# A change to a kernel

A Trainium2 kernel in Tile for eight cores. Each change is traced through the code before it is run; then its result is given, and at the end why.

## The inputs

From the reference program:

~~~python
kernel_name = 'mk_conv_seq_d2_conv_nhwc512_r2_66afb5'
~~~

The reference program's inputs, by name, type and shape, before any split over the cores:

~~~text
x: bfloat16 [2, 32, 32, 256]
L0_conv_gamma: bfloat16 [256]
L0_conv_beta: bfloat16 [256]
L0_conv_wq: bfloat16 [256, 256]
L0_conv_bq: bfloat16 [256]
L0_conv_wk: bfloat16 [256, 256]
L0_conv_bk: bfloat16 [256]
L0_conv_wv: bfloat16 [256, 256]
L0_conv_bv: bfloat16 [256]
L0_conv_wp: bfloat16 [256, 256]
L0_conv_bp: bfloat16 [256]
L1_conv_gn_gamma: bfloat16 [256]
L1_conv_gn_beta: bfloat16 [256]
L1_conv_wq: bfloat16 [256, 256]
L1_conv_bq: bfloat16 [256]
L1_conv_wk: bfloat16 [256, 256]
L1_conv_bk: bfloat16 [256]
L1_conv_wv: bfloat16 [256, 256]
L1_conv_bv: bfloat16 [256]
L1_conv_wo: bfloat16 [256, 256]
L1_conv_bo: bfloat16 [256]
~~~

## The kernel

This version passes the check below.

~~~python
import numpy as np
import concourse.bass as bass
import concourse.tile as tile
from concourse import mybir
from concourse.libnrt import (
    PhysicalAddress,
    get_dma_mask_from_physical,
    logical_to_physical_core_id,
)
from concourse.masks import make_identity
BF = mybir.dt.bfloat16
F32 = mybir.dt.float32
ACTF = mybir.ActivationFunctionType
OP = mybir.AluOpType
ENG = mybir.EngineType
AX = mybir.AxisListType
N = 1024
C = 256
NQ = 256
P = 128
SCALE = 1.0 / 16.0
def input_shard_spec():
    return {"x": ("core_a", None, None, None)}
def _peer(arm, rank):
    phys = logical_to_physical_core_id(
        arm.logical - arm.logical % 8 + rank, arm.node_id_4, trn_type="TRN2"
    )
    pa = PhysicalAddress.from_phys(phys)
    return pa, get_dma_mask_from_physical(arm.pa.phys, phys)
def kernel(tc: tile.TileContext, ins: dict, outs: list) -> None:
    nc = tc.nc
    x = ins["x"].rearrange("b h w c -> (b h w) c")
    out = outs[0].rearrange("b h w c -> (b h w) c")
    W = [
        {k: ins[f"L0_conv_{k}"] for k in ("gamma", "beta", "bq", "bv", "bp", "wq", "wk", "wv", "wp")},
        {
            "gamma": ins["L1_conv_gn_gamma"], "beta": ins["L1_conv_gn_beta"],
            "bq": ins["L1_conv_bq"], "bv": ins["L1_conv_bv"], "bp": ins["L1_conv_bo"],
            "wq": ins["L1_conv_wq"], "wk": ins["L1_conv_wk"], "wv": ins["L1_conv_wv"],
            "wp": ins["L1_conv_wo"],
        },
    ]
    EPS = [1e-5, 1e-6]
    VEC = ("gamma", "beta", "bq", "bv", "bp")
    GA, BE, BQ, BV, BP = range(5)
    with (
        tc.sbuf_pool(name="sb", bufs=1) as sb,
        tc.psum_pool(name="ps", bufs=6) as ps,
        tc.psum_pool(name="pm", bufs=2) as pm,
        tc.manual_schedule(),
    ):
        def pt(name, shape, dtype=F32):
            return ps.tile(list(shape), dtype, name=name, tag="b")
        def mt(name, shape, dtype=F32):
            return pm.tile(list(shape), dtype, name=name, tag="m")
        def mm(o, l, r, start, stop, skip=False):
            nc.tensor.matmul(o, l, r, start=start, stop=stop, skip_group_check=skip)
        def warm(o, n):
            for _ in range(n):
                mm(o, ones[:, 0:P], ones[:, 0:o.shape[-1]], True, True)
        xp = sb.tile([P, 8, C + 4], BF, name="xp")
        xs = xp[:, :, 2:C + 2]
        xr = x.rearrange("(j p) c -> p j c", p=P)
        w = [{k: sb.tile([P, 2, C], BF, name=f"{k}{L}") for k in ("wq", "wk", "wv", "wp")} for L in range(2)]
        vrow = [sb.tile([5, C], BF, name=f"vrow{L}") for L in range(2)]
        ident = sb.tile([P, P], BF, name="ident")
        identf = sb.tile([P, P], F32, name="identf")
        gm = sb.tile([P, P], F32, name="gm_sb")
        gmN = sb.tile([P, P], F32, name="gmN")
        ones = sb.tile([P, 512], BF, name="ones")
        def loadw(eng, L, k):
            eng.dma_start(out=w[L][k][:], in_=W[L][k].rearrange("(h p) d -> p h d", p=P))
        nc.vector.memset(ident[:], 0.0)
        nc.vector.memset(ones[:], 1.0)
        nc.vector.memset(gm[:], 0.125)
        nc.scalar.preload_act_table_set("natural_log_exp_and_others")
        nc.vector.memset(xp[:, :, 1:2], 1.0)
        nc.vector.memset(xp[:, :, C + 2:C + 3], 1.0)
        for q in range(4):
            nc.sync.dma_start(out=xs[:, 2 * q:2 * q + 2, :], in_=xr[:, 2 * q:2 * q + 2, :])
        loadw(nc.sync, 0, "wk")
        loadw(nc.sync, 0, "wq")
        for i in (BV,):
            nc.sync.dma_start(out=vrow[0][i:i + 1, :], in_=W[0][VEC[i]][None, :])
        for k in ("wv", "wp"):
            loadw(nc.sync, 0, k)
        for k in ("wk", "wq", "wv", "wp"):
            loadw(nc.sync, 1, k)
        for i, k in enumerate(VEC):
            nc.sync.dma_start(out=vrow[1][i:i + 1, :], in_=W[1][k][None, :])
        tpid = nc.tensor.partition_id() % 4
        make_identity(nc, ident[:], nomemset=True)
        for i in (GA, BE, BQ, BP):
            nc.gpsimd.dma_start(out=vrow[0][i:i + 1, :], in_=W[0][VEC[i]][None, :])
        gm3 = gm[:].rearrange("p (b i) -> p b i", i=8)
        nc.gpsimd.affine_select(out=gm3, in_=gm3, compare_op=OP.is_ge, fill=0.0, base=0,
                                pattern=[[-8, 16], [0, 8]], channel_multiplier=1)
        nc.gpsimd.affine_select(out=gm3, in_=gm3, compare_op=OP.is_ge, fill=0.0, base=7,
                                pattern=[[8, 16], [0, 8]], channel_multiplier=-1)
        nc.vector.tensor_copy(identf[:], ident[:])
        nc.vector.tensor_scalar(out=gmN[:], in0=gm[:], scalar1=1.0 / N, scalar2=None, op0=OP.mult)
        kT = [sb.tile([P, 2, 2, P], BF, name=f"kT{k}") for k in range(4)]
        vX = [sb.tile([P, 2, C], BF, name=f"vX{k}") for k in range(4)]
        sS = sb.tile([P, 9, 4], F32, name="sS")
        nc.vector.memset(sS[:, 8, 0:4:2], 0.0)
        nc.vector.memset(sS[:, 8, 1:4:2], EPS[1] * N)
        gat = sb.tile([P, 8, 2, C], BF, name="gat")
        own = sb.tile([P, 2, C], BF, name="own")
        wqk = [sb.tile([P, 2, C], BF, name=f"wqk{L}") for L in range(2)]
        wvpa = [sb.tile([P, 2, C], BF, name=f"wvpa{L}") for L in range(2)]
        rq = [sb.tile([P, 2], F32, name=f"rq{L}") for L in range(2)]
        vcol = [sb.tile([P, 2, 5], F32, name=f"vcol{L}") for L in range(2)]
        vcolb = [sb.tile([P, 2, 5], BF, name=f"vcolb{L}") for L in range(2)]
        wkT, wqT, wvT = [None, None], [None, None], [None, None]
        def evac(eng, dst, src):
            if eng is nc.scalar:
                nc.scalar.copy(dst, src)
            else:
                eng.tensor_copy(dst, src)
        def wtrans(L, k):
            p = pt(f"p{k}T{L}", (P, 2, C), BF)
            for dh in range(2):
                for ch in range(2):
                    nc.tensor.transpose(p[:, dh, ch * P:(ch + 1) * P], w[L][k][:, ch, dh * P:(dh + 1) * P], ident[:])
            return p
        def wevac(L, k, p, eng):
            t = sb.tile([P, 2, C], BF, name=f"{k}T{L}")
            evac(eng, t[:], p[:])
            return t
        def wkevac(L, p, eng):
            t = sb.tile([P, 2, C], BF, name=f"wkT{L}")
            if eng is nc.scalar:
                nc.scalar.activation(t[:], p[:], ACTF.Copy, scale=SCALE)
            else:
                eng.tensor_scalar(out=t[:], in0=p[:], scalar1=SCALE, scalar2=None, op0=OP.mult)
            return t
        def rowscale(dst, src, col, eng):
            if eng is nc.scalar:
                nc.scalar.activation(dst, src, ACTF.Identity, scale=col)
            else:
                eng.tensor_scalar(out=dst, in0=src, scalar1=col, scalar2=None, op0=OP.mult)
        def vecs(L, p, start):
            for h in range(2):
                mm(p[:, 5 * h:5 * h + 5], vrow[L][:, h * P:(h + 1) * P], ident[0:5, 0:5], start and h == 0, True, True)
        def vecs2(L, p):
            v = p.rearrange("p (h v) -> p h v", v=5)
            nc.vector.tensor_copy(vcolb[L][:], v)
            nc.vector.tensor_copy(vcol[L][:], v)
        def qb1(L, p):
            for dh in range(2):
                for ch in range(2):
                    mm(p[:, dh:dh + 1], w[L]["wq"][:, ch, dh * P:(dh + 1) * P], vcolb[L][:, ch, BE:BE + 1],
                       False, ch == 1, True)
        def qb2(L, p):
            t = sb.tile([P, 2], BF, name=f"tq{L}")
            nc.vector.tensor_tensor(out=t[:], in0=p, in1=vcol[L][:, :, BQ], op=OP.add)
            return t
        def qb3(L, p, t):
            for ch in range(2):
                for dh in range(2):
                    mm(p[:, ch:ch + 1], wkT[L][:, dh, ch * P:(ch + 1) * P], t[:, dh:dh + 1], False, dh == 1, True)
        def wprod(lT, r, name):
            p = [pt(f"{name}{ch}", (P, C)) for ch in range(2)]
            for ch in range(2):
                for dh in range(2):
                    mm(p[ch][:], lT[:, dh, ch * P:(ch + 1) * P], r[:, dh, :], dh == 0, dh == 1)
            return p
        def wprod1(lT, r, name, alloc=pt):
            p = alloc(name, (P, 2, C))
            for ch in range(2):
                for dh in range(2):
                    mm(p[:, ch, :], lT[:, dh, ch * P:(ch + 1) * P], r[:, dh, :], ch == 0 and dh == 0, dh == 1, True)
            return p
        def xnorm(L, t, xm):
            xn = sb.tile([P, 2, NQ], BF, name=f"xn{L}")
            for h in range(2):
                nc.vector.tensor_scalar(out=xn[:, h, :], in0=xm(h), scalar1=t["mu"][:, h:h + 1],
                                        scalar2=t["rstd"][:, h:h + 1], op0=OP.subtract, op1=OP.mult)
            return xn
        def acols(L, t):
            t["a"] = sb.tile([P, 2], F32, name=f"a{L}")
            t["ra"] = sb.tile([P, 2], F32, name=f"rqa{L}")
            nc.vector.tensor_mul(t["a"][:], t["rstd"][:], vcol[L][:, :, GA])
            nc.vector.tensor_tensor(out=t["ra"][:], in0=rq[L][:], in1=t["a"][:], op=OP.mult)
        def q_mm(L, xn, qt):
            pq = [pt(f"pq{L}{qt}{eh}", (P, P)) for eh in range(2)]
            for eh in (1, 0):
                for h in range(2):
                    mm(pq[eh][:], wqk[L][:, h, eh * P:(eh + 1) * P], xn[:, h, qt * P:(qt + 1) * P], h == 0, h == 1)
            return pq
        def q_ev(L, t, pq, qt):
            qT = sb.tile([P, 2, P], BF, name=f"qT{L}{qt}")
            nc.scalar.activation(qT[:, 1, :], pq[1][:], ACTF.Identity, bias=t["ra"][:, 1:2], scale=t["a"][:, 1:2])
            nc.vector.tensor_scalar(out=qT[:, 0, :], in0=pq[0][:], scalar1=rq[L][:, 0:1],
                                    scalar2=t["a"][:, 0:1], op0=OP.add, op1=OP.mult)
            return qT
        def tvec(L, bb, p):
            for dh in range(2):
                for ch in range(2):
                    mm(p[:, dh:dh + 1], w[L]["wv"][:, ch, dh * P:(dh + 1) * P], bb[:, ch:ch + 1],
                       ch == 0 and dh == 0, ch == 1, True)
            return p
        def tvec2(L, p):
            tv = sb.tile([P, 2], BF, name=f"tv{L}")
            nc.vector.tensor_tensor(out=tv[:], in0=p[:, 0:2], in1=vcol[L][:, :, BV], op=OP.add)
            return tv
        class Att:
            def __init__(s, L, qT, chunks):
                s.L, s.qT, s.chunks = L, qT, chunks
                s.S, s.pPT, s.nmax = {}, {}, [0, 0]
                s.Pm = [sb.tile([P, 8, P], BF, name=f"P{L}{qt}") for qt in range(2)]
                s.PT = [sb.tile([P, 8, P], BF, name=f"PT{L}{qt}") for qt in range(2)]
                s.l = [sb.tile([P, 2], F32, name=f"l{L}{qt}") for qt in range(2)]
                s.nb = [sb.tile([P, 4], F32, name=f"nb{L}{qt}") for qt in range(2)]
            def score(s, qt, g, parts=1):
                t = s.S[qt, g] = pt(f"S{s.L}{qt}{g}", (P, 512))
                first = True
                wd = 512 // parts
                for k in range(parts):
                    for h in range(2):
                        for (c0, cw, rhs) in s.chunks[g]:
                            lo, hi = max(c0, k * wd), min(c0 + cw, (k + 1) * wd)
                            if lo < hi:
                                mm(t[:, lo:hi], s.qT[qt][:, h, :], rhs(h, lo - c0, hi - c0), first, h == 1, True)
                                first = False
            def rowmax(s, qt, g, parts=1):
                wd = 512 // parts
                for k in range(parts):
                    i = s.nmax[qt]
                    s.nmax[qt] += 1
                    nc.vector.reduce_max(s.nb[qt][:, i:i + 1], s.S[qt, g][:, k * wd:(k + 1) * wd], axis=AX.X)
            def halfmax(s, qt, g):
                nc.vector.reduce_max(s.nb[qt][:, g:g + 1], s.S[qt, g][:], axis=AX.X, negate=True)
            def negmax(s, qt):
                nb = s.nb[qt]
                nc.vector.reduce_max(nb[:, 3:4], nb[:, 0:s.nmax[qt]], axis=AX.X, negate=True)
            def exp(s, qt, g):
                nc.scalar.activation(s.Pm[qt][:, 4 * g:4 * g + 4, :], s.S[qt, g][:].rearrange("p (k n) -> p k n", n=P),
                                     ACTF.Exp, bias=s.nb[qt][:, 3:4] if s.L == 0 else s.nb[qt][:, g:g + 1],
                                     accum_out=s.l[qt][:, g:g + 1])
            def trans(s, qt, lo, hi):
                p = s.pPT[qt, lo] = pt(f"pPT{s.L}{qt}{lo}", (P, hi - lo, P), BF)
                for i in range(lo, hi):
                    nc.tensor.transpose(p[:, i - lo, :], s.Pm[qt][:, i, :], ident[:])
            def trans2(s, qt, lo, hi, eng):
                evac(eng, s.PT[qt][:, lo:hi, :], s.pPT[qt, lo][:])
        xT = sb.tile([P, 2, N], BF, name="xT")
        pw = mt("warm0", (P, 512))
        warm(pw[:], 1)
        groups = [list(range(8))]
        shared = [t[:] for t in kT[1:] + vX[1:]] + [sS[:], gat[:]]
        with tc.collective(replica_groups=groups, shared_outs=shared, sems=9) as cc:
            sA, sB, sX = cc.sems[0:3]
            sG = (cc.sems[3:6], cc.sems[6:9])
            gpid = nc.gpsimd.partition_id() % 4
            pG = [pt(f"pG{h}", (P, P + 1)) for h in range(2)]
            def gram(j, h):
                mm(pG[h][:], xs[:, j, h * P:(h + 1) * P], xp[:, j, 1 + h * (P + 1):(h + 1) * (P + 1) + 1], j == 0, j == 7)
            warm(pw[:, 0:P], 1)
            for jp in range(4):
                for h in range(2):
                    for j in (2 * jp, 2 * jp + 1):
                        gram(j, h)
            pk = wtrans(0, "wk")
            pq_ = wtrans(0, "wq")
            mv = sb.tile([P, 2, 2], F32, name="mv")
            jk = sb.tile([P, P], F32, name="jk")
            for h in range(2):
                nc.vector.tensor_tensor_reduce(out=jk[:], in0=pG[h][:, 1 - h:P + 1 - h], in1=identf[:], scale=1.0, scalar=EPS[0] * N,
                                               op0=OP.mult, op1=OP.add, accum_out=mv[:, h, 1:2])
                nc.vector.tensor_copy(mv[:, h, 0:1], pG[h][:, h * P:h * P + 1])
            wkT[0] = wkevac(0, pk, nc.scalar)
            wqT[0] = wevac(0, "wq", pq_, nc.scalar)
            pg0 = mt("pg0", (P, 4))
            mm(pg0[:], gmN[:], mv[:].rearrange("p h s -> p (h s)"), True, True)
            pxo = [pt(f"pxo{h}", (P, 2, P), BF) for h in range(2)]
            for h in range(2):
                for jj in range(2):
                    nc.tensor.transpose(pxo[h][:, jj, :],
                                        xs[:, bass.ds(tpid * 2 + jj, 1), h * P:(h + 1) * P].rearrange("p o c -> p (o c)"),
                                        ident[:])
            n0 = {n: sb.tile([P, 2], F32, name=f"{n}0") for n in ("nv", "lv", "rstd")}
            mu0 = sb.tile([P, 2], F32, name="mu0")
            n0["mu"] = mu0[:]
            for h in range(2):
                nc.vector.tensor_scalar(out=n0["nv"][:, h:h + 1], in0=pg0[:, 2 * h:2 * h + 1],
                                        scalar1=pg0[:, 2 * h:2 * h + 1], scalar2=pg0[:, 2 * h + 1:2 * h + 2],
                                        op0=OP.mult, op1=OP.subtract)
            nc.scalar.activation(n0["lv"][:], n0["nv"][:], ACTF.Ln, scale=-1.0)
            nc.scalar.activation(n0["rstd"][:], n0["lv"][:], ACTF.Exp, scale=-0.5)
            pxT = {}
            def xtrans(g, h, alloc=pt):
                p = pxT[g, h] = alloc(f"pxT{g}{h}", (P, 4, P), BF)
                for i in range(4):
                    nc.tensor.transpose(p[:, i, :], xs[:, 4 * g + i, h * P:(h + 1) * P], ident[:])
            def xtev(g, h, eng):
                evac(eng, xT[:, h, g * 512:(g + 1) * 512], pxT[g, h][:].rearrange("p i n -> p (i n)"))
            xtrans(0, 0)
            nc.vector.tensor_copy(mu0[:], pg0[:, 0:4:2])
            vq0 = mt("vq0", (P, 16))
            vecs(0, vq0[:, 0:10], True)
            vecs2(0, vq0[:, 0:10])
            xtev(0, 0, nc.vector)
            pwqk = wprod(wqT[0], wkT[0], "pwqk0")
            qb1(0, vq0[:, 10:12])
            for h in range(2):
                rowscale(wqk[0][:, h, :], pwqk[h][:], vcol[0][:, h, GA:GA + 1], nc.scalar)
            xn = sb.tile([P, 2, NQ], BF, name="xn0")
            def xn0(h):
                nc.vector.tensor_scalar(out=xn[:, h, :], in0=pxo[h][:].rearrange("p t n -> p (t n)"),
                                        scalar1=mu0[:, h:h + 1], scalar2=n0["rstd"][:, h:h + 1],
                                        op0=OP.subtract, op1=OP.mult)
            xn0(0)
            tq = qb2(0, vq0[:, 10:12])
            xn0(1)
            xtrans(0, 1)
            xtrans(1, 0)
            qb3(0, vq0[:, 12:14], tq)
            n0["a"] = sb.tile([P, 2], F32, name="a0")
            n0["ra"] = sb.tile([P, 2], F32, name="rqa0")
            ma0 = sb.tile([P, 2], F32, name="ma0")
            bb0 = sb.tile([P, 2], BF, name="bb0")
            nc.vector.tensor_mul(n0["a"][:], n0["rstd"][:], vcol[0][:, :, GA])
            nc.vector.tensor_copy(rq[0][:], vq0[:, 12:14])
            nc.vector.tensor_tensor(out=ma0[:], in0=n0["mu"], in1=n0["a"][:], op=OP.mult)
            nc.vector.tensor_tensor(out=n0["ra"][:], in0=rq[0][:], in1=n0["a"][:], op=OP.mult)
            xtev(0, 1, nc.scalar)
            pqs = [q_mm(0, xn, qt) for qt in range(2)]
            xtrans(1, 1, mt)
            qT0 = [None, None]
            qT0[0] = q_ev(0, n0, pqs[0], 0)
            xtev(1, 0, nc.scalar)
            xtev(1, 1, nc.vector)
            qT0[1] = q_ev(0, n0, pqs[1], 1)
            nc.vector.tensor_tensor(out=bb0[:], in0=vcol[0][:, :, BE], in1=ma0[:], op=OP.subtract)
            xoT = sb.tile([P, 2, NQ], BF, name="xoT")
            nc.gpsimd.tensor_copy(xoT[:], xT[:, :, bass.ds(gpid * NQ, NQ)])
            A = Att(0, qT0, [[(0, 512, (lambda h, lo, hi, g=g: xT[:, h, g * 512 + lo:g * 512 + hi]))] for g in range(2)])
            A.score(0, 0, 2)
            A.rowmax(0, 0)
            A.score(0, 1)
            p = wtrans(0, "wv")
            wvT[0] = wevac(0, "wv", p, nc.scalar)
            A.score(1, 0)
            A.rowmax(0, 1)
            A.negmax(0)
            A.score(1, 1)
            A.exp(0, 0)
            A.rowmax(1, 0)
            A.rowmax(1, 1)
            A.exp(0, 1)
            A.negmax(1)
            A.exp(1, 0)
            A.exp(1, 1)
            pwv = wprod1(wvT[0], w[0]["wp"], "pwvp0", mt)
            for h in range(2):
                rowscale(wvpa[0][:, h, :], pwv[:, h, :], n0["a"][:, h:h + 1], nc.scalar)
            ptc0 = mt("ptc0", (P, 4))
            ptv0 = tvec(0, bb0, ptc0)
            zT0 = sb.tile([P, 2, 2, P], BF, name="zT0")
            po, rlb = [None] * 2, [None] * 2
            sq = sb.tile([P, P], BF, name="sq")
            sqv = sb.tile([P, P], BF, name="sqv")
            pxt = {}
            def pv_0(qt, lo, hi):
                if lo == 0:
                    po[qt] = pt(f"po0{qt}", (P, 2, P))
                for kt in range(lo, hi):
                    for h in range(2):
                        mm(po[qt][:, h, :], xs[:, kt, h * P:(h + 1) * P], A.PT[qt][:, kt, :],
                           kt == 0 and h == 0, kt == 7, True)
            rl0 = [sb.tile([P, 1], F32, name=f"rl0{qt}") for qt in range(2)]
            dg = [sb.tile([P, P], BF, name=f"dg{qt}") for qt in range(2)]
            def rl_recip(qt):
                ls = sb.tile([P, 1], F32, name=f"ls0{qt}")
                nc.vector.tensor_tensor(out=ls[:], in0=A.l[qt][:, 0:1], in1=A.l[qt][:, 1:2], op=OP.add)
                nc.vector.reciprocal(rl0[qt][:], ls[:])
            def rl_diag(qt):
                nc.vector.tensor_scalar(out=dg[qt][:], in0=ident[:], scalar1=rl0[qt][:], scalar2=None, op0=OP.mult)
            def rl_bcast(qt):
                prl = pt(f"prl{qt}", (P, P))
                mm(prl[:], ones[:, 0:P], dg[qt][:], True, True)
                rlb[qt] = sb.tile([P, P], F32, name=f"rlb{qt}")
                nc.scalar.copy(rlb[qt][:], prl[:])
            def z0(qt):
                nc.vector.tensor_tensor(out=zT0[:, qt, :, :], in0=po[qt][:],
                                        in1=rlb[qt][:, None, :].to_broadcast([P, 2, P]), op=OP.mult)
            def keys(qt):
                for eh in (1, 0):
                    pxt[qt, eh] = pt(f"pxt{qt}{eh}", (P, P))
                mm(pxt[qt, 1][:], ident[:], xoT[:, 1, qt * P:(qt + 1) * P], True, False)
                for eh in (1, 0):
                    for h in range(2):
                        mm(pxt[qt, eh][:], wvpa[0][:, h, eh * P:(eh + 1) * P], zT0[:, qt, h, :],
                           eh == 0 and h == 0, h == 1)
            def keys2(qt):
                k = kT[0][:, qt, :, :]
                nc.scalar.activation(k[:, 1, :], pxt[qt, 1][:], ACTF.Identity, bias=cc0[:, 1:2],
                                     accum_out=sS[:, qt, 2:3])
                nc.vector.scalar_tensor_tensor(out=k[:, 0, :], in0=pxt[qt, 0][:], scalar=cc0[:, 0:1],
                                               in1=xoT[:, 0, qt * P:(qt + 1) * P],
                                               op0=OP.add, op1=OP.add, accum_out=sS[:, qt, 0:1])
                nc.scalar.activation(sq[:], pxt[qt, 1][:], ACTF.Square, bias=cc0[:, 1:2], accum_out=sS[:, qt, 3:4])
                nc.vector.tensor_tensor_reduce(out=sqv[:], in0=k[:, 0, :], in1=k[:, 0, :], scale=1.0, scalar=0.0,
                                               op0=OP.mult, op1=OP.add, accum_out=sS[:, qt, 1:2])
            A.trans(0, 0, 4)
            A.trans2(0, 0, 4, nc.vector)
            tv0 = tvec2(0, ptv0)
            A.trans(0, 4, 8)
            A.trans2(0, 4, 8, nc.vector)
            for eh in range(2):
                for dh in range(2):
                    mm(ptc0[:, 2 + eh:3 + eh], w[0]["wp"][:, dh, eh * P:(eh + 1) * P], tv0[:, dh:dh + 1], False, dh == 1, True)
            pv_0(0, 0, 4)
            rl_recip(0)
            rl_diag(0)
            A.trans(1, 0, 4)
            A.trans2(1, 0, 4, nc.vector)
            pv_0(0, 4, 6)
            cc0 = sb.tile([P, 2], F32, name="cc0")
            rl_recip(1)
            A.trans(1, 4, 8)
            A.trans2(1, 4, 8, nc.vector)
            rl_diag(1)
            pv_0(0, 6, 8)
            rl_bcast(0)
            pv_0(1, 0, 4)
            nc.vector.tensor_tensor(out=cc0[:], in0=ptc0[:, 2:4], in1=vcol[0][:, :, BP], op=OP.add)
            z0(0)
            pv_0(1, 4, 6)
            rl_bcast(1)
            pv_0(1, 6, 8)
            keys(0)
            z0(1)
            keys2(0)
            keys(1)
            keys2(1)
            pk = wtrans(1, "wk")
            pq_ = wtrans(1, "wq")
            wkT[1] = wkevac(1, pk, nc.scalar)
            wqT[1] = wevac(1, "wq", pq_, nc.vector)
            pm1 = mt("pm1", (P, 16))
            vecs(1, pm1[:, 0:10], True)
            pwvT = wtrans(1, "wv")
            vecs2(1, pm1[:, 0:10])
            wvT[1] = wevac(1, "wv", pwvT, nc.vector)
            px1 = pt("px1", (P, 2, C), BF)
            for qt in range(2):
                for h in range(2):
                    nc.tensor.transpose(px1[:, qt, h * P:(h + 1) * P], kT[0][:, qt, h, :], ident[:])
            x1n = sb.tile([P, 2, C], BF, name="x1n")
            evac(nc.vector, x1n[:], px1[:])
            qb1(1, pm1[:, 10:12])
            tq = qb2(1, pm1[:, 10:12])
            def xfer(m, src, dst, pa, sem):
                return bass.RemoteDMATransfer(dma_engine_mask=m, src=src,
                                              dst=bass.Dst(dst, rid=pa.rid, pnc=pa.pnc, write_sem=sem.sem))
            def send(arm, src, dsts, sems):
                for k, sub in ((2, 0x00FF), (3, 0xFF00), (1, 0xFFFF)):
                    pa, mask = _peer(arm, (arm.logical % 8) ^ k)
                    assert mask & sub == sub
                    cc.remote_dma_fused([xfer(sub, src, dsts(k), pa, sems(k))])
            for arm in tc.SwitchCoreId([ENG.Pool], n=128):
                send(arm, sS[:, 0:2, :], lambda k: sS[:, 2 * k:2 * k + 2, :], lambda k: sB)
                send(arm, kT[0][:], lambda k: kT[k][:], lambda k: sA)
            cc.wait_inc(sB, 32, acquire=[sS[:, 2:8, :]])
            pg1 = mt("pg1", (P, 36))
            mm(pg1[:], gmN[:], sS[:].rearrange("p k s -> p (k s)"), True, True)
            pwqk = wprod1(wqT[1], wkT[1], "pwqk1")
            qb3(1, pm1[:, 12:14], tq)
            pwvp1 = wprod(wvT[1], w[1]["wp"], "pwvp1")
            warm(mt("warm4", (P, 512))[:], 2)
            pgs1 = sb.tile([P, 4], F32, name="pgs1")
            nc.vector.reduce_sum(pgs1[:], pg1[:].rearrange("p (k s) -> p s k", s=4), axis=AX.X)
            n1 = {n: sb.tile([P, 2], F32, name=f"{n}1") for n in ("m2", "nv", "lv", "rstd")}
            n1["mu"] = pgs1[:, 0:4:2]
            nc.vector.tensor_tensor(out=n1["m2"][:], in0=n1["mu"], in1=n1["mu"], op=OP.mult)
            nc.vector.tensor_tensor(out=n1["nv"][:], in0=pgs1[:, 1:4:2], in1=n1["m2"][:], op=OP.subtract)
            nc.scalar.activation(n1["lv"][:], n1["nv"][:], ACTF.Ln)
            nc.scalar.activation(n1["rstd"][:], n1["lv"][:], ACTF.Exp, scale=-0.5)
            rowscale(wqk[1][:, 0, :], pwqk[:, 0, :], vcol[1][:, 0, GA:GA + 1], nc.scalar)
            rowscale(wqk[1][:, 1, :], pwqk[:, 1, :], vcol[1][:, 1, GA:GA + 1], nc.scalar)
            nc.vector.tensor_copy(rq[1][:], pm1[:, 12:14])
            n1["a"] = sb.tile([P, 2], F32, name="a1")
            nc.vector.tensor_mul(n1["a"][:], n1["rstd"][:], vcol[1][:, :, GA])
            xn = xnorm(1, n1, lambda h: kT[0][:, :, h, :])
            n1["ra"] = sb.tile([P, 2], F32, name="rqa1")
            nc.vector.tensor_tensor(out=n1["ra"][:], in0=rq[1][:], in1=n1["a"][:], op=OP.mult)
            ma1 = sb.tile([P, 2], F32, name="ma1")
            bb1 = sb.tile([P, 2], BF, name="bb1")
            nc.vector.tensor_tensor(out=ma1[:], in0=n1["mu"], in1=n1["a"][:], op=OP.mult)
            for h, eng in enumerate((nc.scalar, nc.vector)):
                rowscale(wvpa[1][:, h, :], pwvp1[h][:], n1["a"][:, h:h + 1], eng)
            nc.vector.tensor_tensor(out=bb1[:], in0=vcol[1][:, :, BE], in1=ma1[:], op=OP.subtract)
            pqs = [q_mm(1, xn, qt) for qt in range(2)]
            qT1 = [q_ev(1, n1, pqs[qt], qt) for qt in range(2)]
            pvx = [None, None]
            def vown(qt):
                pvx[qt] = pt(f"pvx{qt}", (P, C))
                for h in range(2):
                    mm(pvx[qt][:], kT[0][:, qt, h, :], wvpa[1][:, h, :], h == 0, h == 1)
                nc.scalar.copy(vX[0][:, qt, :], pvx[qt][:])
            vown(0)
            ptv1 = tvec(1, bb1, mt("ptv1", (P, 2)))
            tv1 = tvec2(1, ptv1)
            vown(1)
            for arm in tc.SwitchCoreId([ENG.Pool], n=128):
                for qt in range(2):
                    send(arm, vX[0][:, qt, :], lambda k: vX[k][:, qt, :], lambda k: sX)
            cc.wait_inc(sA, 32, acquire=[kT[k][:] for k in range(1, 4)])
            A = Att(1, qT1,
                    [[(i * NQ, NQ, (lambda h, lo, hi, k=2 * g + i: kT[k][:, lo // P:hi // P, h, :])) for i in range(2)]
                     for g in range(2)])
            A.score(0, 0, 2)
            A.halfmax(0, 0)
            A.score(0, 1)
            A.halfmax(0, 1)
            A.score(1, 0)
            A.exp(0, 0)
            A.halfmax(1, 0)
            A.score(1, 1)
            pcr1 = mt("pcr1", (P, C))
            mm(pcr1[:], tv1[:, 0:1].to_broadcast([P, P]), w[1]["wp"][:, 0, :], True, False)
            for h in range(2):
                mm(pcr1[:, h * P:(h + 1) * P], vcolb[1][:, h, BP:BP + 1].to_broadcast([P, P]), ident[:], False, False, True)
            mm(pcr1[:], tv1[:, 1:2].to_broadcast([P, P]), w[1]["wp"][:, 1, :], False, True)
            cr1 = sb.tile([P, C], F32, name="cr1")
            A.exp(0, 1)
            nc.scalar.copy(cr1[:], pcr1[:])
            r1 = sb.tile([P, 2, C], F32, name="r1")
            for t in range(2):
                nc.gpsimd.tensor_tensor(out=r1[:, t, :], in0=x1n[:, t, :], in1=cr1[:], op=OP.add)
            f1 = [sb.tile([P, 2], F32, name=f"f1{qt}") for qt in range(2)]
            nm1 = sb.tile([P, 2], F32, name="nm1")
            g1 = [sb.tile([P, 2], F32, name=f"g1{qt}") for qt in range(2)]
            lj = sb.tile([P, 2], F32, name="lj")
            ls1 = sb.tile([P, 2], F32, name="ls1")
            rl1 = sb.tile([P, 2], F32, name="rl1")
            def fac0(qt):
                nc.vector.tensor_tensor(out=nm1[:, qt:qt + 1], in0=A.nb[qt][:, 0:1], in1=A.nb[qt][:, 1:2], op=OP.min)
            def fac1(qt):
                nc.scalar.activation(f1[qt][:], A.nb[qt][:, 0:2], ACTF.Exp, bias=nm1[:, qt:qt + 1], scale=-1.0)
            def fac2(qt):
                nc.vector.tensor_tensor_reduce(out=lj[:], in0=f1[qt][:], in1=A.l[qt][:, 0:2], scale=1.0, scalar=0.0,
                                               op0=OP.mult, op1=OP.add, accum_out=ls1[:, qt:qt + 1])
            def fac3(qt):
                nc.vector.reciprocal(rl1[:, qt:qt + 1], ls1[:, qt:qt + 1])
            def fac4(qt, eng):
                eng.tensor_scalar(out=g1[qt][:], in0=f1[qt][:], scalar1=rl1[:, qt:qt + 1], scalar2=None, op0=OP.mult)
            fac0(0)
            A.halfmax(1, 1)
            fac1(0)
            A.exp(1, 0)
            fac0(1)
            fac2(0)
            A.exp(1, 1)
            fac1(1)
            cc.wait_inc(sX, 64, acquire=[vX[k][:] for k in range(1, 4)])
            po1 = {}
            tA = [sb.tile([P, C], F32, name=f"tA{qt}") for qt in range(2)]
            def pv_1(qt, g, lo=0, hi=4):
                if lo == 0:
                    po1[qt, g] = pt(f"po1{qt}{g}", (P, C))
                for i in range(lo, hi):
                    kt = 4 * g + i
                    mm(po1[qt, g][:], A.PT[qt][:, kt, :], vX[kt // 2][:, kt % 2, :], i == 0, i == 3)
            def part(qt):
                nc.vector.scalar_tensor_tensor(out=tA[qt][:], in0=po1[qt, 0][:], scalar=g1[qt][:, 0:1], in1=r1[:, qt, :],
                                               op0=OP.mult, op1=OP.add)
            def final(qt):
                nc.vector.scalar_tensor_tensor(out=own[:, qt, :], in0=po1[qt, 1][:], scalar=g1[qt][:, 1:2], in1=tA[qt][:],
                                               op0=OP.mult, op1=OP.add)
            A.trans(0, 0, 4)
            A.trans2(0, 0, 4, nc.vector)
            fac3(0)
            A.trans(0, 4, 8)
            A.trans2(0, 4, 8, nc.vector)
            fac4(0, nc.vector)
            pv_1(0, 0)
            part(0)
            A.trans(1, 0, 4)
            A.trans2(1, 0, 4, nc.vector)
            pv_1(0, 1, 0, 2)
            A.trans(1, 4, 8)
            A.trans2(1, 4, 8, nc.scalar)
            fac2(1)
            fac3(1)
            fac4(1, nc.gpsimd)
            pv_1(0, 1, 2, 4)
            final(0)
            pv_1(1, 0)
            part(1)
            pv_1(1, 1)
            final(1)
            outr = out.rearrange("(r t p) e -> p t r e", r=8, p=P)
            parts = (((1, 2), (2, 6), (6, 8)), ((1, 4), (4, 6), (6, 8)))
            for arm in tc.SwitchCoreId([ENG.Pool, ENG.SP, ENG.Activation], n=128):
                rank = arm.logical % 8
                if rank == 0:
                    def store(eng, qt, i):
                        lo, hi = parts[qt][i]
                        n = sum(16 if r < 4 else 8 for r in range(lo, hi))
                        cc.wait_inc(sG[qt][i], n, acquire=[gat[:, lo:hi, qt, :]])
                        eng.dma_start(out=outr[:, qt, lo:hi, :], in_=gat[:, lo:hi, qt, :])
                    nc.sync.dma_start(out=outr[:, 0, 0, :], in_=own[:, 0, :])
                    store(nc.sync, 0, 0)
                    nc.sync.dma_start(out=outr[:, 1, 0, :], in_=own[:, 1, :])
                    store(nc.scalar, 0, 1)
                    store(nc.sync, 0, 2)
                    store(nc.scalar, 1, 0)
                    store(nc.sync, 1, 1)
                    store(nc.scalar, 1, 2)
                else:
                    pa, mask = _peer(arm, 0)
                    for qt in range(2):
                        i = [j for j, (lo, hi) in enumerate(parts[qt]) if lo <= rank < hi][0]
                        cc.remote_dma_fused([xfer(mask, own[:, qt, :], gat[:, rank, qt, :], pa, sG[qt][i])])
~~~

## The check

Each version is built for the chip and then run in the instruction-level simulator with its race detector on. The run must end, and the outputs must be finite and agree with the reference within bounds. A version can fail by a data race, a semaphore race, a deadlock, NaN or inf, wrong values, a read of memory that it has not written, or a refusal by the build. The simulator fills memory that was never written with NaN and refuses most reads of bytes that still belong to an earlier tile. Tile gives a tile its slot at its first write; tiles of one tag take their slots in the order in which the code first writes them, while other ready work may be reordered; a deadlock over slots is found when the kernel is built.

## Change 1, to the kernel above

~~~diff
--- before.py
+++ after.py
@@ -451,7 +451,12 @@
             x1n = sb.tile([P, 2, C], BF, name="x1n")
             evac(nc.vector, x1n[:], px1[:])
             qb1(1, pm1[:, 10:12])
+            for dh in range(2):
+                for ch in range(2):
+                    mm(pm1[:, 14 + dh:15 + dh], w[1]["wv"][:, ch, dh * P:(dh + 1) * P], vcolb[1][:, ch, BE:BE + 1],
+                       False, ch == 1, True)
             tq = qb2(1, pm1[:, 10:12])
+            tv1 = tvec2(1, pm1[:, 14:16])
             def xfer(m, src, dst, pa, sem):
                 return bass.RemoteDMATransfer(dma_engine_mask=m, src=src,
                                               dst=bass.Dst(dst, rid=pa.rid, pnc=pa.pnc, write_sem=sem.sem))
@@ -463,13 +468,24 @@
             for arm in tc.SwitchCoreId([ENG.Pool], n=128):
                 send(arm, sS[:, 0:2, :], lambda k: sS[:, 2 * k:2 * k + 2, :], lambda k: sB)
                 send(arm, kT[0][:], lambda k: kT[k][:], lambda k: sA)
+            pwqk = [pt(f"pwqk1{ch}", (P, C)) for ch in range(2)]
+            for dh in range(2):
+                mm(pwqk[0][:], wqT[1][:, dh, 0:P], wkT[1][:, dh, :], dh == 0, dh == 1)
             cc.wait_inc(sB, 32, acquire=[sS[:, 2:8, :]])
             pg1 = mt("pg1", (P, 36))
             mm(pg1[:], gmN[:], sS[:].rearrange("p k s -> p (k s)"), True, True)
-            pwqk = wprod1(wqT[1], wkT[1], "pwqk1")
+            for dh in range(2):
+                mm(pwqk[1][:], wqT[1][:, dh, P:C], wkT[1][:, dh, :], dh == 0, dh == 1)
             qb3(1, pm1[:, 12:14], tq)
             pwvp1 = wprod(wvT[1], w[1]["wp"], "pwvp1")
-            warm(mt("warm4", (P, 512))[:], 2)
+            for h in range(2):
+                rowscale(wqk[1][:, h, :], pwqk[h][:], vcol[1][:, h, GA:GA + 1], nc.scalar)
+            pcr1 = mt("pcr1", (P, C))
+            warm(pcr1[:], 3)
+            mm(pcr1[:], tv1[:, 0:1].to_broadcast([P, P]), w[1]["wp"][:, 0, :], True, False)
+            for h in range(2):
+                mm(pcr1[:, h * P:(h + 1) * P], vcolb[1][:, h, BP:BP + 1].to_broadcast([P, P]), ident[:], False, False, True)
+            mm(pcr1[:], tv1[:, 1:2].to_broadcast([P, P]), w[1]["wp"][:, 1, :], False, True)
             pgs1 = sb.tile([P, 4], F32, name="pgs1")
             nc.vector.reduce_sum(pgs1[:], pg1[:].rearrange("p (k s) -> p s k", s=4), axis=AX.X)
             n1 = {n: sb.tile([P, 2], F32, name=f"{n}1") for n in ("m2", "nv", "lv", "rstd")}
@@ -478,35 +494,32 @@
             nc.vector.tensor_tensor(out=n1["nv"][:], in0=pgs1[:, 1:4:2], in1=n1["m2"][:], op=OP.subtract)
             nc.scalar.activation(n1["lv"][:], n1["nv"][:], ACTF.Ln)
             nc.scalar.activation(n1["rstd"][:], n1["lv"][:], ACTF.Exp, scale=-0.5)
-            rowscale(wqk[1][:, 0, :], pwqk[:, 0, :], vcol[1][:, 0, GA:GA + 1], nc.scalar)
-            rowscale(wqk[1][:, 1, :], pwqk[:, 1, :], vcol[1][:, 1, GA:GA + 1], nc.scalar)
+            for h in range(2):
+                rowscale(wvpa[1][:, h, :], pwvp1[h][:], vcol[1][:, h, GA:GA + 1], nc.scalar)
+            cr1 = sb.tile([P, C], F32, name="cr1")
+            nc.scalar.copy(cr1[:], pcr1[:])
+            r1 = sb.tile([P, 2, C], F32, name="r1")
+            nc.gpsimd.tensor_tensor(out=r1[:, 0, :], in0=x1n[:, 0, :], in1=cr1[:], op=OP.add)
             nc.vector.tensor_copy(rq[1][:], pm1[:, 12:14])
             n1["a"] = sb.tile([P, 2], F32, name="a1")
             nc.vector.tensor_mul(n1["a"][:], n1["rstd"][:], vcol[1][:, :, GA])
             xn = xnorm(1, n1, lambda h: kT[0][:, :, h, :])
             n1["ra"] = sb.tile([P, 2], F32, name="rqa1")
             nc.vector.tensor_tensor(out=n1["ra"][:], in0=rq[1][:], in1=n1["a"][:], op=OP.mult)
-            ma1 = sb.tile([P, 2], F32, name="ma1")
-            bb1 = sb.tile([P, 2], BF, name="bb1")
-            nc.vector.tensor_tensor(out=ma1[:], in0=n1["mu"], in1=n1["a"][:], op=OP.mult)
-            for h, eng in enumerate((nc.scalar, nc.vector)):
-                rowscale(wvpa[1][:, h, :], pwvp1[h][:], n1["a"][:, h:h + 1], eng)
-            nc.vector.tensor_tensor(out=bb1[:], in0=vcol[1][:, :, BE], in1=ma1[:], op=OP.subtract)
             pqs = [q_mm(1, xn, qt) for qt in range(2)]
             qT1 = [q_ev(1, n1, pqs[qt], qt) for qt in range(2)]
             pvx = [None, None]
             def vown(qt):
                 pvx[qt] = pt(f"pvx{qt}", (P, C))
                 for h in range(2):
-                    mm(pvx[qt][:], kT[0][:, qt, h, :], wvpa[1][:, h, :], h == 0, h == 1)
-                nc.scalar.copy(vX[0][:, qt, :], pvx[qt][:])
+                    mm(pvx[qt][:], xn[:, h, qt * P:(qt + 1) * P], wvpa[1][:, h, :], h == 0, h == 1)
+                evac(nc.vector if qt else nc.scalar, vX[0][:, qt, :], pvx[qt][:])
             vown(0)
-            ptv1 = tvec(1, bb1, mt("ptv1", (P, 2)))
-            tv1 = tvec2(1, ptv1)
             vown(1)
             for arm in tc.SwitchCoreId([ENG.Pool], n=128):
                 for qt in range(2):
                     send(arm, vX[0][:, qt, :], lambda k: vX[k][:, qt, :], lambda k: sX)
+            nc.gpsimd.tensor_tensor(out=r1[:, 1, :], in0=x1n[:, 1, :], in1=cr1[:], op=OP.add)
             cc.wait_inc(sA, 32, acquire=[kT[k][:] for k in range(1, 4)])
             A = Att(1, qT1,
                     [[(i * NQ, NQ, (lambda h, lo, hi, k=2 * g + i: kT[k][:, lo // P:hi // P, h, :])) for i in range(2)]
@@ -519,17 +532,7 @@
             A.exp(0, 0)
             A.halfmax(1, 0)
             A.score(1, 1)
-            pcr1 = mt("pcr1", (P, C))
-            mm(pcr1[:], tv1[:, 0:1].to_broadcast([P, P]), w[1]["wp"][:, 0, :], True, False)
-            for h in range(2):
-                mm(pcr1[:, h * P:(h + 1) * P], vcolb[1][:, h, BP:BP + 1].to_broadcast([P, P]), ident[:], False, False, True)
-            mm(pcr1[:], tv1[:, 1:2].to_broadcast([P, P]), w[1]["wp"][:, 1, :], False, True)
-            cr1 = sb.tile([P, C], F32, name="cr1")
             A.exp(0, 1)
-            nc.scalar.copy(cr1[:], pcr1[:])
-            r1 = sb.tile([P, 2, C], F32, name="r1")
-            for t in range(2):
-                nc.gpsimd.tensor_tensor(out=r1[:, t, :], in0=x1n[:, t, :], in1=cr1[:], op=OP.add)
             f1 = [sb.tile([P, 2], F32, name=f"f1{qt}") for qt in range(2)]
             nm1 = sb.tile([P, 2], F32, name="nm1")
             g1 = [sb.tile([P, 2], F32, name=f"g1{qt}") for qt in range(2)]
@@ -551,8 +554,6 @@
             A.halfmax(1, 1)
             fac1(0)
             A.exp(1, 0)
-            fac0(1)
-            fac2(0)
             A.exp(1, 1)
             fac1(1)
             cc.wait_inc(sX, 64, acquire=[vX[k][:] for k in range(1, 4)])
@@ -571,15 +572,17 @@
                 nc.vector.scalar_tensor_tensor(out=own[:, qt, :], in0=po1[qt, 1][:], scalar=g1[qt][:, 1:2], in1=tA[qt][:],
                                                op0=OP.mult, op1=OP.add)
             A.trans(0, 0, 4)
+            fac2(0)
             A.trans2(0, 0, 4, nc.vector)
+            fac0(1)
             fac3(0)
             A.trans(0, 4, 8)
             A.trans2(0, 4, 8, nc.vector)
             fac4(0, nc.vector)
             pv_1(0, 0)
-            part(0)
             A.trans(1, 0, 4)
             A.trans2(1, 0, 4, nc.vector)
+            part(0)
             pv_1(0, 1, 0, 2)
             A.trans(1, 4, 8)
             A.trans2(1, 4, 8, nc.scalar)
~~~

### Trace

1. The diff, hunk by hunk:
 - Hunk 1 writes `pm1[:, 14:16]` (tag "m") by matmul and moves `tv1` there.
 - Hunk 2 makes `pwqk` two tag "b" tiles, the first filled before the `sB` wait, and brings `pcr1` (tag "m") forward in place of `warm4`.
 - Hunk 3 moves `cr1` and `r1` forward, scales `wvpa[1]` by gamma, drops `ma1`/`bb1`, makes `vown` read `xn`, and drops `ptv1`.
 - Hunk 4 removes the late `pcr1`/`cr1`/`r1`.
 - Hunk 5 removes `fac0(1)` and `fac2(0)` ahead of `A.exp(1, 1)`.
 - Hunk 6 re-inserts `fac2(0)` and `fac0(1)` after `A.trans(0, 0, 4)`, and moves `part(0)` later.

2. Do columns 14 and 15 of `pm1` start clean? `vecs(1, pm1[:, 0:10], True)` starts only with h = 0, which clears the bits of its bank. The Trainium skill's PSUM page says a matmul without `first_mm` overwrites where the bit is clear and adds where it is set. For dh = 0, ch = 0 writes column 14 (bit clear, overwrite) and ch = 1 adds; dh = 1 does the same in column 15. `qb1` used 10:12 and `qb3` uses 12:14, so nothing overlaps. The operand `vcolb[1][:, ch, BE:BE + 1]` is written by `vecs2(1, ...)`, which stands earlier. `w[1]["wv"]` is loaded at the top.

3. `tvec2(1, pm1[:, 14:16])` slices `p[:, 0:2]`, which is the whole two columns, and adds `vcol[1][:, :, BV]`. It has one PSUM input and one SBUF input on VectorE, which is legal. `tv1` becomes beta·wv + bv.

4. Is the new algebra the same? The value path was kT·(a·wvp) plus (beta − mu·a)·wv. It is now xn·(gamma·wvp) plus beta·wv, with xn = (x − mu)·rstd. `vown` multiplies `xn[:, h, qt * P:(qt + 1) * P]`, a [128, 128] stationary with channels on partitions, by `wvpa[1][:, h, :]`. The two are equal up to bf16 rounding. The removed `bb1` and `ptv1` have no reader left.

5. The split `pwqk`: old `wprod1` took `lT[:, dh, ch * P:(ch + 1) * P]`. New tile 0 takes `wqT[1][:, dh, 0:P]` and tile 1 takes `P:C`, each with its own start on dh = 0. Both `wqT[1]` and `wkT[1]` are written earlier. The readers are `pwqk[h][:]`, one tile per h. Shapes are [128, 256] fp32, 1 KiB, inside a bank.

6. Tag "m" has 2 slots. At `warm(pcr1[:], 3)` the live tiles are `pm1` and `pg1`. Can TensorE wait there for ever? Releasing `pg1` needs `reduce_sum(pgs1)`; releasing `pm1` needs the `rq[1]` copy. Both are VectorE instructions further down. Ahead of the `rq[1]` copy, VectorE does `tvec2`, `reduce_sum`, `m2` and `nv`. Those need `pg1` and `pm1`, whose matmuls all stand before `pcr1` on TensorE. None of these reads `pcr1`, so there is no cycle whichever slot is taken.

7. Tag "b" has 6 slots. The order is pkT, pqT, pwvT, px1, pwqk10, pwqk11, pwvp10, pwvp11, four pq, pvx0, pvx1. `pwvp10` and `pwvp11` fall on the slots of pkT and pqT, freed by `wkevac` and `wevac`. The pq tiles need pwvT, px1 and the two pwqk slots, freed by evacuations whose own inputs come from earlier TensorE work. pvx follows on pwvp, freed by ScalarE's `rowscale(wvpa[1])`. No release stands behind its own waiter.

8. `pcr1` contents: three warm matmuls of ones land first, then the real group starts with start = True on all 256 columns, so the ones vanish. The two bias matmuls use `ident[:]` and the last one adds dh = 1. `cr1` is a ScalarE copy from PSUM; `r1` on GpSimd reads only SBUF (`x1n`, `cr1`). The second half of `r1` stands after the sends, still ahead of `part(1)`.

9. The waits on `sB`, `sA` and `sX` keep their values 32, 32 and 64, and the sends are untouched. The `kT` and `vX` sources are still written before their sends.

10. Now the softmax factors. After the diff the code reads `fac1(0)`, `A.exp(1, 0)`, `A.exp(1, 1)`, `fac1(1)`, then the `sX` wait, definitions, `A.trans(0, 0, 4)`, `fac2(0)`, `trans2`, `fac0(1)`. Who writes `nm1[:, 1:2]` before `fac1(1)`? `fac1(qt)` runs `activation(f1[qt][:], A.nb[qt][:, 0:2], ACTF.Exp, bias=nm1[:, qt:qt + 1], scale=-1.0)`, so with qt = 1 it reads column 1.

11. The writers of `nm1` are only the calls of `fac0`. `fac0(0)` writes `nm1[:, 0:1]`, column 0, and comes before `fac1(0)`. `fac0(1)` writes column 1 and stands after `fac1(1)`. The tile is created by `sb.tile([P, 2], F32, name="nm1")` with no memset. Its name is its own and `bufs=1`, so no earlier tile left data under that tag.

12. Could a schedule still put `fac0(1)` first? Dependencies follow the order of tracing: `fac1(1)` reads and the later `fac0(1)` writes, which makes a write-after-read edge. So `fac0(1)` waits for `fac1(1)`, and the reverse order cannot arise. It is therefore no data race and no hang. The slot of `nm1` exists thanks to `fac0(0)`, so the build has a place for it.

13. Hence `fac1(1)` takes 128 bias values that nothing ever wrote. The simulator's fill is NaN there. If execution went on, `f1[1]` would be NaN, then `ls1[:, 1:2]`, `rl1`, `g1[1]` and `own[:, 1, :]`. Every core has the same code.

14. Remaining places: `fac2(0)` reads `f1[0]` and `A.l[0]`, both written by earlier ScalarE work, and precedes `fac3(0)`. `part(0)` moved behind `trans2(1, 0, 4)`, still after `pv_1(0, 0)` and `r1[:, 0, :]`, and before `final(0)`. `po1[0, 0]` is merely held a little longer, with six slots and earlier score tiles already released by their exps.

15. Weighing: the PSUM bits, the slots and the algebra hold. One fault is certain on every schedule: `fac1(1)` reads `nm1[:, 1:2]` before any write of it. It should be met as a read of never-written memory; the same fault could instead be reported as the NaN it feeds into `f1[1]`, which makes E the second choice.

Verdict before the run: it reads memory that it has not written, or goes out of bounds (chance of passing: 3 in 100).

### Result

The version read memory that it had not written, or went out of bounds.

~~~text
concourse.bass_interp.WorkerFailure: Worker process crashed during simulation: 1 (exit code 1), 2 (exit code 1), 3 (exit code 1), 4 (exit code 1), 5 (exit code 1), 6 (exit code 1), 7 (exit code 1)
Worker 1 raised RuntimeError: Attempt to read data for sbuf tensor nm1_2187 (id: 111) accessed memory that's uninitialized
(The other workers' errors are in this exception's `raised`, and on stderr.)
~~~

## Trying a fix

Steps 10 to 13 found this fault. The message's sbuf tensor nm1 is the tile whose column 1 `fac1(1)` takes as bias while its only writer, `fac0(1)`, stands later. The repair must write that column first, after `A.halfmax(1, 1)`; `fac2(0)` may stay where the change put it.

~~~diff
--- before.py
+++ after.py
@@ -555,4 +555,5 @@
             fac1(0)
             A.exp(1, 0)
+            fac0(1)
             A.exp(1, 1)
             fac1(1)
@@ -575,5 +576,4 @@
             fac2(0)
             A.trans2(0, 0, 4, nc.vector)
-            fac0(1)
             fac3(0)
             A.trans(0, 4, 8)
~~~

`fac0(1)` now follows both `halfmax` calls that write `A.nb[1]` and precedes `fac1(1)`, so all bias values exist. It allocates no tile and waits only for work traced earlier, so it adds no slot or cycle. The remaining risk is a fault hidden behind the first one, in the new value algebra or the earlier `pcr1`; steps 2 to 8 speak against that. Chance of passing: 91 in 100.

The patched version passed the check.

The run confirms the new order and, with it, the rest of the change, in the simulator only, since the patched version was not run on a chip. The patch cures the fault: the bias column is filled before its reader. It gives up one part of the change, the later place of `fac0(1)` on VectorE, and keeps the moves of `fac2(0)` and `part(0)`.

## Why change 1 failed

The rule is define before use in code order: Tile orders accesses to a tile as they are traced, so a later write is made to follow an earlier read and cannot supply it. It comes from Tile's tracking of accesses and from the code. In the kernel before the change `fac0(1)` stood ahead of `fac1(1)`, with `fac2(0)` and `A.exp(1, 1)` between them.

A chip could be harmed (not run): the activation would take whatever bytes lie in that column as bias. `f1[1]` feeds `ls1`, `g1[1]` and the second query tile of `own`. Since `g1[1]` is `f1[1]` over a sum weighted by the same `f1[1]`, a moderate finite bias would cancel; NaN, or a value that makes the exponential overflow or underflow, would spoil the rows of that tile on the partitions that hold it.

The trace in hindsight. The forecast before the first run was right, by the right cause. Steps 10 to 12 decided it, and they hold. The result settles which of unwritten read and NaN is met first. That the PSUM columns 14 and 15, the "m" and "b" slots and the xn-based value path hold agrees with the patched version, which keeps those lines and passed. Step 12 leaned on Tile's access tracking. No left-out line was needed.

To carry over. When a change moves small helper calls that communicate through columns of one tile, list each column's writer and reader in the new order; a column written for another index does not cover it.
